# A change to a kernel

A Trainium2 kernel in Tile. Each change is traced through the code before it is run; then its result is given, and at the end why.

## The inputs

From the reference program:

~~~python
kernel_name = 'mk_flamingo_gated_d1_seqx_r2_4d1db9'
~~~

The reference program's inputs, by name, type and shape:

~~~text
x: float32 [8, 512, 512]
ctx_1024: float32 [8, 512, 512]
g_xattn: float32 [1]
g_ffn: float32 [1]
L0_xattn_Wq: float32 [512, 512]
L0_xattn_bq: float32 [512]
L0_xattn_Wk: float32 [512, 512]
L0_xattn_bk: float32 [512]
L0_xattn_Wv: float32 [512, 512]
L0_xattn_bv: float32 [512]
L0_xattn_Wo: float32 [512, 512]
L0_xattn_bo: float32 [512]
L0_ffn_Wr: float32 [512, 8]
L0_ffn_br: float32 [8]
L0_ffn_W1: float32 [8, 512, 2048]
L0_ffn_b1: float32 [8, 2048]
L0_ffn_W2: float32 [8, 2048, 512]
L0_ffn_b2: float32 [8, 512]
~~~

## The kernel

This version passes the check below.

~~~python
from contextlib import ExitStack
import concourse.bass as bass
import concourse.tile as tile
from concourse import mybir
from concourse.masks import make_identity
from concourse._compat import with_exitstack
F32 = mybir.dt.float32
BF16 = mybir.dt.bfloat16
I32 = mybir.dt.int32
AF = mybir.ActivationFunctionType
ALU = mybir.AluOpType
AX = mybir.AxisListType
PSUM = bass.MemoryType.PSUM
DRAM = bass.MemoryType.DRAM
P = 128
B, S, D = 8, 512, 512
NH, HD = 16, 32
QH = P // HD
DC = D // P
TT = S // P
NT = B * TT
E, HID = 8, 2048
HC = HID // P
CAP = 615
CH = 308
C2 = 2 * CH
NST = 5
COLS = [min(P, C2 - s * P) for s in range(NST)]
BL = 32
LB = [c // DC for c in COLS]
ROWS = [P, P, P, P, 112]
SPARE = NST * P
EPS = 1e-5
SCALE = 1.0 / float(HD) ** 0.5
BITS = 30
LEVEL = 3
NC = (1 << LEVEL) - 1
NONE = 1024
@with_exitstack
def gated_block(ctx: ExitStack, tc: tile.TileContext, a: dict, out: bass.AP):
    nc = tc.nc
    const = ctx.enter_context(tc.tile_pool(name="const", bufs=1))
    keep = ctx.enter_context(tc.tile_pool(name="keep", bufs=1))
    dram = ctx.enter_context(tc.tile_pool(name="dram", bufs=1, space=DRAM))
    ident = const.tile([P, P], F32, name="ident")
    make_identity(nc, ident)
    nhalf = const.tile([P, 1], F32, name="nhalf")
    nc.gpsimd.memset(nhalf, -0.5)
    def rows_of(ap, n, name):
        t = const.tile([P, n], F32, name=name)
        nc.sync.dma_start(out=t, in_=ap.partition_broadcast(P))
        return t
    logits = keep.tile([P, NT, E], F32, name="logits")
    probs_e = keep.tile([P, NT, E], F32, name="probs_e")
    gate = keep.tile([P, NT, E], F32, name="gate")
    xn_rows = dram.tile([B * S + SPARE, D + E], F32, name="xn_rows")
    tg_x = rows_of(a["g_xattn"], 1, "tg_x")
    nc.scalar.activation(tg_x, tg_x, AF.Tanh)
    tg_f = rows_of(a["g_ffn"], 1, "tg_f")
    nc.scalar.activation(tg_f, tg_f, AF.Tanh)
    br_c = const.tile([P, 1], F32, name="br_c")
    wr = const.tile([P, DC, HD], F32, name="wr")
    for t in (br_c, wr):
        nc.gpsimd.memset(t, 0.0)
    def iota(name, shape, pattern, base=0, per_row=0, dt=F32):
        t = const.tile(shape, dt, name=name)
        nc.gpsimd.iota(
            t, pattern, base=base, channel_multiplier=per_row, allow_small_or_imprecise_dtypes=True
        )
        return t
    e_m8 = iota("e_m8", [P, E], [[1, E]], base=-E)
    e_m16 = iota("e_m16", [P, E], [[1, E]], base=-2 * E)
    lane = iota("lane", [P, P], [[1, P]])
    row_no = iota("row_no", [P, 1], [[0, 1]], per_row=1)
    tile_no = iota("tile_no", [P, NST], [[1, NST]])
    tok_tile = iota("tok_tile", [P, NT], [[1, NT]])
    spare = iota("spare", [P, NST], [[P, NST]], base=B * S, per_row=1)
    at_r = iota("at_r", [P, P], [[0, P]], per_row=1, dt=I32)
    at_c = iota("at_c", [P, P], [[1, P]], dt=I32)
    behind = const.tile([P, P], BF16, name="behind")
    nc.vector.tensor_tensor(behind, at_r, at_c, ALU.is_ge)
    nc.vector.tensor_scalar(behind, behind, -1.0, None, ALU.mult)
    all_p = const.tile([P, P], BF16, name="all_p")
    nc.gpsimd.memset(all_p, 1.0)
    ones = const.tile([P, NT], F32, name="ones")
    nc.gpsimd.memset(ones, 1.0)
    steps = iota("steps", [P, NC], [[1, NC]], base=1, dt=I32)
    none = const.tile([P, D + E], F32, name="none")
    nc.gpsimd.memset(none, 0.0)
    def late_loads():
        for j in range(TT):
            nc.sync.dma_start(out=br_c[j * HD : j * HD + E, :], in_=a["br"].rearrange("(e o) -> e o", o=1))
        nc.sync.dma_start(out=wr[:, :, :E], in_=a["Wr"].rearrange("(c p) e -> p c e", p=P))
        for s in range(NST):
            r = slice(B * S + s * P, B * S + (s + 1) * P)
            nc.sync.dma_start(out=xn_rows[r, :], in_=none)
            nc.sync.dma_start(out=out[r, :], in_=none[:, :D])
    chosen = {}
    def choose_max(pool, b):
        mx = pool.tile([P, TT], F32, tag="mx", name="mx")
        lg = logits[:, b * TT : (b + 1) * TT, :]
        nc.vector.tensor_reduce(mx, lg, AX.X, ALU.max)
        pr = probs_e[:, b * TT : (b + 1) * TT, :]
        nc.vector.tensor_tensor(pr, lg, mx.unsqueeze(2).to_broadcast([P, TT, E]), ALU.subtract)
    def choose_exp(b):
        pr = probs_e[:, b * TT : (b + 1) * TT, :]
        nc.scalar.activation(pr, pr, AF.Exp)
    def choose_probs(pool, b):
        pr = probs_e[:, b * TT : (b + 1) * TT, :]
        sm = pool.tile([P, TT], F32, tag="sm", name="sm")
        nc.vector.tensor_reduce(sm, pr, AX.X, ALU.add)
        nc.vector.reciprocal(sm, sm)
        nc.vector.tensor_tensor(pr, pr, sm.unsqueeze(2).to_broadcast([P, TT, E]), ALU.mult)
        weight = pool.tile([P, TT, E], F32, tag="weight", name="weight")
        nc.gpsimd.tensor_scalar(weight, pr, tg_f, None, ALU.mult)
        nc.sync.dma_start(
            out=xn_rows[b * S : (b + 1) * S, D:].rearrange("(j p) e -> p j e", p=P), in_=weight
        )
    def choose_largest(pool, b, k):
        shape = [P, TT, E]
        p = probs_e[:, b * TT : (b + 1) * TT, :]
        if k:
            rest = pool.tile(shape, F32, tag="rest", name="rest")
            nc.vector.scalar_tensor_tensor(rest, chosen[b, 0], -2.0, p, ALU.mult, ALU.add)
            p = rest
        m = pool.tile([P, TT], F32, tag="m", name="m")
        nc.vector.tensor_reduce(m, p, AX.X, ALU.max)
        oh = chosen[b, k] = pool.tile(shape, F32, tag=f"oh{k}", name=f"oh{k}")
        nc.vector.tensor_tensor(oh, p, m.unsqueeze(2).to_broadcast(shape), ALU.is_equal)
        nc.vector.scalar_tensor_tensor(
            oh, oh, -float(E), e_m8.unsqueeze(1).to_broadcast(shape), ALU.mult, ALU.add
        )
        nc.vector.tensor_reduce(m, oh, AX.X, ALU.min)
        nc.vector.tensor_tensor(
            oh, e_m16.unsqueeze(1).to_broadcast(shape), m.unsqueeze(2).to_broadcast(shape), ALU.is_equal
        )
    def choose_gates(b):
        oh0, oh1 = chosen.pop((b, 0)), chosen.pop((b, 1))
        g = gate[:, b * TT : (b + 1) * TT, :]
        nc.vector.tensor_tensor(oh0, oh0, oh1, ALU.add)
        nc.vector.tensor_tensor(g, probs_e[:, b * TT : (b + 1) * TT, :], oh0, ALU.mult)
        nc.vector.scalar_tensor_tensor(g, oh0, -1.0, g, ALU.add, ALU.add)
    with ExitStack() as at:
        wts = at.enter_context(tc.tile_pool(name="wts", bufs=1))
        acts = at.enter_context(tc.tile_pool(name="acts", bufs=2))
        probs = at.enter_context(tc.tile_pool(name="probs", bufs=2))
        small = at.enter_context(tc.tile_pool(name="small", bufs=4))
        ps_s = at.enter_context(tc.tile_pool(name="ps_s", bufs=2, space=PSUM))
        ps_t = at.enter_context(tc.tile_pool(name="ps_t", bufs=1, space=PSUM))
        ps_p = at.enter_context(tc.tile_pool(name="ps_p", bufs=1, space=PSUM))
        ps_o = at.enter_context(tc.tile_pool(name="ps_o", bufs=2, space=PSUM))
        x_in, ctx_t, xn_t, q_t, k_t, v_s, o_t = {}, {}, {}, {}, {}, {}, {}
        w = {}
        def load_w(n, first=0, end=D):
            if first == 0:
                w[n] = wts.tile([P, DC, D], F32, name=f"w{n}")
            o = slice(first, end)
            nc.sync.dma_start(
                out=w[n][:, :, o], in_=a[f"W{n}_t"][:, o].rearrange("(c p) o -> p c o", p=P)
            )
        def load_ctx(b, parts=1):
            ctx_t[b] = acts.tile([P, DC, S], F32, tag="ctx_t", name=f"ctx_t{b}")
            src = a["ctx_t"][b].rearrange("(c p) s -> p c s", p=P)
            n = DC // parts
            for i in range(parts):
                r = slice(i * n, (i + 1) * n)
                nc.sync.dma_start(out=ctx_t[b][:, r, :], in_=src[:, r, :])
        def load_x(b, j, use):
            t = acts.tile([P, D], F32, tag=f"x_{use}", name=f"x_{use}", bufs=2 + 2 * use)
            nc.sync.dma_start(out=t, in_=a["x"][b, j * P : (j + 1) * P, :])
            x_in[use, b, j] = t
        def load_bias(n):
            t = wts.tile([P, DC], F32, name=f"b{n}")
            nc.sync.dma_start(out=t, in_=a[f"b{n}_t"])
            return t
        stat = {}
        def norm_stats(key, src):
            mv = small.tile([P, 2], F32, name="mv")
            st = small.tile([P, 6], F32, name="bnst")
            nc.vector.bn_stats(st, src)
            nc.vector.bn_aggr(mv, st)
            rstd = small.tile([P, 1], F32, name="rstd")
            nc.vector.tensor_scalar(rstd, mv[:, 1:2], EPS, None, ALU.add)
            nc.gpsimd.tensor_tensor(rstd, rstd, nhalf, ALU.pow)
            stat[key] = (src, mv, rstd)
        def norm_apply(key):
            src, mv, rstd = stat.pop(key)
            xn = probs.tile([P, D], F32, tag="xn", name="xn", bufs=3)
            nc.vector.tensor_scalar(xn, src, mv[:, 0:1], rstd, ALU.subtract, ALU.mult)
            return xn
        def turned(src):
            pt = ps_t.tile([P, DC, P], F32, tag="pt", name="pt")
            for c in range(DC):
                nc.tensor.transpose(pt[:, c, :], src[:, c * P : (c + 1) * P], ident)
            return pt
        rows_n = {}
        def ln1_stats(b, j):
            norm_stats((1, b, j), x_in.pop((1, b, j)))
        def ln1_apply(b, j):
            rows_n[1, b, j] = norm_apply((1, b, j))
        def ln1_turn(b, j):
            if j == 0:
                xn_t[b] = acts.tile([P, DC, S], F32, tag="xn_t", name=f"xn_t{b}")
            pt = turned(rows_n.pop((1, b, j)))
            nc.scalar.copy(xn_t[b][:, :, j * P : (j + 1) * P], pt)
        def ln2_stats(b, j):
            norm_stats((2, b, j), x_in[2, b, j])
        def ln2_apply(b, j):
            t = b * TT + j
            xn = norm_apply((2, b, j))
            nc.sync.dma_start(out=out[t * P : (t + 1) * P, :], in_=x_in.pop((2, b, j)))
            nc.sync.dma_start(out=xn_rows[t * P : (t + 1) * P, :D], in_=xn)
            rows_n[2, b, j] = xn
        def ln2_turn(b, j):
            if j == 0:
                rows_n[3, b] = probs.tile([P, DC, TT, P], F32, tag="xn2_t", name="xn2_t", bufs=1)
            pt = turned(rows_n.pop((2, b, j)))
            nc.scalar.copy(rows_n[3, b][:, :, j, :], pt)
        def route(b):
            xt = rows_n.pop((3, b))
            pl = ps_t.tile([P, S], F32, tag="pt", name="pl")[:, :P]
            for c in range(DC):
                for j in range(TT):
                    nc.tensor.matmul(
                        pl[j * HD : (j + 1) * HD, :],
                        lhsT=wr[:, c, :],
                        rhs=xt[:, c, j, :],
                        start=(c == 0),
                        stop=(c == DC - 1),
                    )
            lt = small.tile([P, P], F32, name="lt", bufs=1)
            nc.scalar.activation(lt, pl, AF.Identity, bias=br_c)
            rows_n[4, b] = lt
        def route_turn(b):
            pl = ps_t.tile([P, S], F32, tag="pt", name="pl_t")[:, :P]
            nc.tensor.transpose(pl, rows_n.pop((4, b)), ident)
            nc.vector.tensor_copy(
                logits[:, b * TT : (b + 1) * TT, :], pl.rearrange("p (j e) -> p j e", j=TT)[:, :, :E]
            )
        def group(lhs, rhs, ps=None):
            if ps is None:
                ps = ps_p.tile([P, S], F32, tag="pj", name="pj")
            for ic in range(DC):
                nc.tensor.matmul(ps, lhsT=lhs(ic), rhs=rhs(ic), start=(ic == 0), stop=(ic == DC - 1))
            return ps
        def cols(i):
            return slice(i * P, (i + 1) * P)
        def proj_q(b, c, ps=None):
            ps = group(lambda ic: w["q"][:, ic, cols(c)], lambda ic: xn_t[b][:, ic, :], ps)
            q_t[b, c] = acts.tile([P, S], F32, tag="q_t", name="q_t")
            nc.scalar.activation(
                q_t[b, c].rearrange("p (t j q) -> p t q j", t=TT, q=DC),
                ps.rearrange("p (t q j) -> p t q j", t=TT, q=DC),
                AF.Identity,
                bias=bq[:, c : c + 1],
                scale=SCALE,
            )
        def proj_k(b, c, ps=None):
            ps = group(lambda ic: w["k"][:, ic, cols(c)], lambda ic: ctx_t[b][:, ic, :], ps)
            k_t[b, c] = acts.tile([P, S], F32, tag="k_t", name="k_t")
            nc.scalar.activation(
                k_t[b, c].rearrange("p (g c i) -> p c g i", g=DC, c=DC),
                ps.rearrange("p (c g i) -> p c g i", g=DC, c=DC),
                AF.Identity,
                bias=bk[:, c : c + 1],
            )
        def proj_v(b, j, ps=None):
            if j == 0:
                v_s[b] = acts.tile([P, TT, D], F32, tag="v_s", name=f"v_s{b}")
            ps = group(lambda ic: ctx_t[b][:, ic, cols(j)], lambda ic: w["v"][:, ic, :], ps)
            nc.vector.tensor_tensor(v_s[b][:, j, :], ps, bv_b, ALU.add)
        def add_bo(b, j):
            x = x_in[2, b, j]
            nc.gpsimd.tensor_tensor(x, x, bo_b, ALU.add)
        def proj_o(b, j, ps=None):
            x = x_in[2, b, j]
            ps = group(lambda ic: o_t[b][:, ic, cols(j)], lambda ic: w["o"][:, ic, :], ps)
            nc.vector.scalar_tensor_tensor(x, ps, tg_x, x, ALU.mult, ALU.add)
        p_sb, laid_p, p_t, sums, values = {}, {}, {}, {}, {}
        def scores(u):
            b, c, qc = u
            if qc == 0:
                sums[b, c] = small.tile([P, TT, QH], F32, name="sums", bufs=2)
            ps = [ps_s.tile([P, 2, S], F32, tag="s", name="s") for _ in range(2)]
            for i in range(QH):
                r = slice(i * HD, (i + 1) * HD)
                nc.tensor.matmul(
                    ps[i // 2][:, i % 2, :],
                    lhsT=q_t[b, c][r, cols(qc)],
                    rhs=k_t[b, c][r, :],
                    start=True,
                    stop=True,
                )
            nm = small.tile([P, QH], F32, name="nm")
            for i in range(2):
                nc.vector.tensor_reduce(nm[:, 2 * i : 2 * i + 2], ps[i], AX.X, ALU.max, negate=True)
            return ps, nm
        def soften(u, ps, nm):
            b, c, qc = u
            pr = probs.tile([P, DC, QH, P], F32, tag="pr", name="pr")
            for i in range(QH):
                nc.scalar.activation(
                    pr[:, :, i, :],
                    ps[i // 2][:, i % 2, :].rearrange("p (g k) -> p g k", g=DC),
                    AF.Exp,
                    bias=nm[:, i : i + 1],
                    accum_out=sums[b, c][:, qc, i : i + 1],
                )
            laid_p[u] = probs.tile([P, DC, QH, P], F32, tag="laid_p", name="laid_p")
            for g in (0, 2, 1, 3):
                (nc.sync if g < 2 else nc.scalar).dma_start(
                    out=laid_p[u][g * BL : (g + 1) * BL].rearrange("p q h k -> p (q h k)"),
                    in_=pr[:, g].rearrange("p h k -> p (h k)"),
                )
        def turn_heads(u, heads):
            if heads[0] == 0:
                p_t[u] = probs.tile([P, QH, TT, P], F32, tag="p_t", name="p_t")
            for i in heads:
                nc.vector.transpose(
                    p_t[u][:, i].rearrange("p c (q j) -> p q c j", q=DC),
                    laid_p[u][:, :, i].rearrange("p q (c i) -> p q c i", c=DC),
                )
        def weighted(u):
            b, c, qc = u
            if qc == 0:
                values[b, c] = ps_o.tile([P, S], F32, tag="po", name="po")
            pt = p_t.pop(u)
            for kc in range(TT):
                for i in range(QH):
                    h = QH * c + i
                    nc.tensor.matmul(
                        values[b, c][i * HD : (i + 1) * HD, cols(qc)],
                        lhsT=v_s[b][:, kc, h * HD : (h + 1) * HD],
                        rhs=pt[:, i, kc, :],
                        start=(kc == 0),
                        stop=(kc == TT - 1),
                    )
        def over_sums(b, c):
            rc = small.tile([P, TT, QH], F32, name="rc", bufs=2)
            nc.vector.reciprocal(rc, sums.pop((b, c)))
            wide = small.tile([P, TT, QH, HD], F32, name="wide", bufs=1)
            nc.gpsimd.tensor_copy(wide, rc.unsqueeze(3).to_broadcast([P, TT, QH, HD]))
            return wide
        def divide(b, c, wide):
            if c == 0:
                o_t[b] = acts.tile([P, DC, S], F32, tag="o_t", name=f"o_t{b}")
            pt = ps_t.tile([P, TT, P], F32, tag="pt", name="pt_r")
            for qc in range(TT):
                nc.tensor.transpose(pt[:, qc, :], wide[:, qc, :, :].rearrange("p h d -> p (h d)"), ident)
            over = probs.tile([P, S], F32, tag="over", name="over", bufs=1)
            nc.scalar.copy(
                over.rearrange("p (t q j) -> p t q j", t=TT, q=DC),
                pt.rearrange("p t (j q) -> p t q j", q=DC),
            )
            nc.vector.tensor_tensor(o_t[b][:, c, :], values.pop((b, c)), over, ALU.mult)
        pre, main, more = {}, {}, {}
        def put(table, b, t, f, *args):
            n = b * DC * TT + t
            assert n < B * DC * TT
            table.setdefault(n, []).append((f, *args))
        def put_ln2(b, when, b_at, j, t):
            put(more, b_at, t - 4, add_bo, b, j)
            put(main, b_at, t, proj_o, b, j)
            put(pre, b_at, t + 1, ln2_stats, b, j)
            put(pre, b_at, t + 2, ln2_apply, b, j)
            put(more, b_at, t + 3, ln2_turn, b, j)
            if j == TT - 1:
                put(more, b_at, when[0], route, b)
                put(more, b_at, when[1], route_turn, b)
                put(pre, b_at, when[2], choose_max, small, b)
                put(more, b_at, when[2], choose_exp, b)
                put(pre, b_at, when[3], choose_probs, small, b)
                if len(when) > 4:
                    put(pre, b_at, when[4], choose_largest, small, b, 0)
                    put(pre, b_at, when[5], choose_largest, small, b, 1)
                    put(pre, b_at, when[6], choose_gates, b)
        for b in range(B):
            for c in range(DC):
                t = c * TT
                if b * DC + c + 1 < B * DC:
                    put(main, b, t, proj_q, *divmod(b * DC + c + 1, DC))
                    put(main, b, t + 1, proj_k, *divmod(b * DC + c + 1, DC))
                if b + 1 < B:
                    put(main, b, t + 2, proj_v, b + 1, c)
                    if b:
                        put_ln2(b - 1, (19, 21, 22, 23, 25, 26, 27), b, c, t + 3)
            if b + 1 < B:
                for j, at_t in enumerate(((1, 2, 3), (2, 4, 5), (3, 6, 7), (9, 10, 11))):
                    put(pre, b, at_t[0], ln1_stats, b + 1, j)
                    put(pre, b, at_t[1], ln1_apply, b + 1, j)
                    put(more, b, at_t[2], ln1_turn, b + 1, j)
        for j, t in enumerate((2, 3, 6, 7)):
            put_ln2(B - 2, (11, 13, 14, 15), B - 1, j, t)
        for j in range(TT):
            put(more, B - 1, 12 + j, add_bo, B - 1, j)
        def loads(b, c, qc):
            if (c, qc) == (2, 2) and b + 2 < B:
                load_ctx(b + 2, DC)
            if qc == 0:
                if b + 1 < B and c == 0:
                    for j in range(2, TT):
                        load_x(b + 1, j, 1)
                if b + 2 < B and c == 3:
                    for j in range(2):
                        load_x(b + 2, j, 1)
                if c == DC - 1:
                    for j in range({B - 1: TT, B - 2: 2}.get(b, 1)):
                        load_x(b, j, 2)
                elif b == B - 1 and c == 0:
                    load_x(b - 1, 2, 2)
                    load_x(b - 1, 3, 2)
                elif 0 < b < B - 1:
                    load_x(b - 1, c + 1, 2)
        with tc.manual_schedule():
            bk = load_bias("k")
            bq = load_bias("q")
            load_w("k", 0, P)
            load_ctx(0, DC)
            bv_b = wts.tile([P, D], F32, name="bv_b")
            nc.sync.dma_start(out=bv_b, in_=a["bv"].partition_broadcast(P))
            load_w("v")
            for j in range(TT):
                load_x(0, j, 1)
            load_w("q", 0, P)
            load_w("k", P, D)
            load_w("q", P, D)
            load_ctx(1)
            for j in range(2):
                load_x(1, j, 1)
            load_w("o")
            bo_b = wts.tile([P, D], F32, name="bo_b")
            nc.sync.dma_start(out=bo_b, in_=a["bo"].partition_broadcast(P))
            late_loads()
            nc.gpsimd.tensor_scalar(bq, bq, SCALE, None, ALU.mult)
            def other():
                return ps_o.tile([P, S], F32, tag="po", name="pj_o")
            proj_k(0, 0)
            ln1_stats(0, 0)
            ln1_stats(0, 1)
            ln1_apply(0, 0)
            ln1_stats(0, 2)
            ln1_apply(0, 1)
            proj_v(0, 0, other())
            ln1_stats(0, 3)
            ln1_apply(0, 2)
            proj_v(0, 1)
            ln1_turn(0, 0)
            ln1_apply(0, 3)
            for j in range(1, TT):
                ln1_turn(0, j)
            proj_q(0, 0, other())
            units = [(b, c, qc) for b in range(B) for c in range(DC) for qc in range(TT)]
            soften(units[0], *scores(units[0]))
            proj_v(0, 2)
            proj_v(0, 3, other())
            nc.gpsimd.tensor_scalar(bo_b, bo_b, tg_x, None, ALU.mult)
            last = B - 1
            for n in range(len(units) + 2):
                if n < len(units):
                    loads(*units[n])
                done = units[n - 1] if 0 < n <= len(units) else None
                if done:
                    turn_heads(done, (0, 1))
                nxt = units[n + 1] if n + 1 < len(units) else None
                if nxt:
                    ps, nm = scores(nxt)
                for f, *args in pre.pop(n, ()):
                    f(*args)
                of = units[n - 2] if n > 1 else None
                if of:
                    weighted(of)
                    if of[2] == TT - 1:
                        wide = over_sums(*of[:2])
                if nxt:
                    soften(nxt, ps, nm)
                if done:
                    turn_heads(done, (2, 3))
                    laid_p.pop(done)
                if n == len(units):
                    choose_largest(small, last - 1, 0)
                    choose_largest(small, last - 1, 1)
                    choose_gates(last - 1)
                for f, *args in main.pop(n, ()):
                    f(*args)
                if of and of[2] == TT - 1:
                    divide(*of[:2], wide)
                for f, *args in more.pop(n, ()):
                    f(*args)
            assert not pre and not main and not more
            banks = [ps_s.tile([P, 2, S], F32, tag="s", name="s_o")[:, 0, :] for _ in range(2)]
            banks.append(ps_p.tile([P, S], F32, tag="pj", name="pj"))
            banks.append(ps_o.tile([P, S], F32, tag="po", name="po"))
            def project(j):
                proj_o(last, j, banks[j])
                ln2_stats(last, j)
                ln2_apply(last, j)
            project(0)
            project(1)
            project(2)
            ln2_turn(last, 0)
            project(3)
            for j in range(1, TT):
                ln2_turn(last, j)
            route(last)
            route_turn(last)
            choose_max(small, last)
            choose_exp(last)
            choose_probs(small, last)
            choose_largest(small, last, 0)
            choose_largest(small, last, 1)
            choose_gates(last)
            nc.scalar.activation(small.tile([P, 1], F32, name="idle"), tg_f, AF.Silu)
    rt = ctx.enter_context(tc.tile_pool(name="rt", bufs=1))
    hot = ctx.enter_context(tc.tile_pool(name="hot", bufs=2))
    wp = ctx.enter_context(tc.tile_pool(name="wp", bufs=1))
    ps_h = ctx.enter_context(tc.tile_pool(name="ps_h", bufs=6, space=PSUM))
    ps_x = ctx.enter_context(tc.tile_pool(name="ps_x", bufs=2, space=PSUM))
    tt, stt, ts = nc.vector.tensor_tensor, nc.vector.scalar_tensor_tensor, nc.vector.tensor_scalar
    tt_g = nc.gpsimd.tensor_tensor
    def rtile(name, shape, dt=F32):
        return rt.tile(shape, dt, name=name)
    b1 = rtile("b1", [P, E * HC])
    nc.sync.dma_start(out=b1, in_=a["b1_t"])
    b2 = rtile("b2", [P, E * DC])
    nc.sync.dma_start(out=b2, in_=a["b2_t"])
    NP = HC // 2
    def sums_of(a11, a12, a21, a22, s1, s2, s4):
        tt_g(s1, a21, a22, ALU.add)
        tt_g(s2, s1, a11, ALU.subtract)
        tt_g(a21, a11, a21, ALU.subtract)
        tt_g(s4, a12, s2, ALU.subtract)
    w1, s1w = {}, {}
    def load_w1(e, i):
        t = wp.tile([P, DC, 2, P], F32, tag="w1", name="w1", bufs=4)
        for g in range(2):
            c0 = (i + g * NP) * P
            nc.sync.dma_start(
                out=t[:, :, g, :], in_=a["W1"][e, :, c0 : c0 + P].rearrange("(c p) h -> p c h", p=P)
            )
        w1[e, i] = t
    def sum_w1(e, i):
        t = w1[e, i]
        s = wp.tile([P, 3, 2, P], F32, tag="s1w", name="s1w", bufs=2)
        sums_of(t[:, 0:2, 0, :], t[:, 2:4, 0, :], t[:, 0:2, 1, :], t[:, 2:4, 1, :], s[:, 0], s[:, 1], s[:, 2])
        s1w[e, i] = s
    w2, s2w = {}, {}
    def load_w2(e, m, k, g, bufs):
        t = wp.tile([P, NP, P], F32, tag=f"w2_{k}{g}", name=f"w2_{k}{g}", bufs=bufs)
        r, c0 = slice(k * NP * P, (k + 1) * NP * P), (m + g * DC // 2) * P
        nc.sync.dma_start(out=t, in_=a["W2"][e, r, c0 : c0 + P].rearrange("(c p) d -> p c d", p=P))
        w2[e, m, k, g] = t
    def sum_w2(e, m):
        a = [w2[e, m, k, g] for g in range(2) for k in range(2)]
        s2w[e, m] = [wp.tile([P, NP, P], F32, tag=f"s2w{i}", name=f"s2w{i}") for i in range(3)]
        for i in range(0, NP, 2):
            sums_of(*(t[:, i : i + 2] for t in (*a, *s2w[e, m])))
    slots = rtile("slots", [P, E, NST], I32)
    found = {}
    def candidates(e):
        thr = hot.tile([P, 1], I32, tag="thr", name="thr", bufs=4)
        nc.vector.memset(thr, 0)
        cand = hot.tile([P, NC], I32, tag="cand", name="cand")
        ts(cand, steps, BITS - LEVEL, None, ALU.logical_shift_left)
        found[e] = (BITS - LEVEL, thr, cand, None)
        count(e)
    def count(e):
        shift, thr, cand, _ = found[e]
        mask = hot.tile([P, NC, NT], BF16, tag="mask", name="mask")
        tt(
            mask,
            gate[:, :, e].unsqueeze(1).to_broadcast([P, NC, NT]),
            cand.bitcast(F32).unsqueeze(2).to_broadcast([P, NC, NT]),
            ALU.is_ge,
        )
        cnt = hot.tile([P, NC], BF16, tag="cnt", name="cnt")
        with nc.allow_low_precision(reason="whole numbers up to 32"):
            nc.vector.tensor_reduce(cnt, mask, AX.X, ALU.add)
        found[e] = (shift, thr, cand, cnt)
    def narrow(e):
        shift, thr, _, cnt = found[e]
        ps = ps_x.tile([P, NC], F32, tag="x", name="cnt_ps")
        nc.tensor.matmul(ps, lhsT=all_p, rhs=cnt, start=True, stop=True)
        if shift:
            ahead = hot.tile([P, NC], I32, tag="ahead", name="ahead")
            ts(ahead, steps, shift - LEVEL, None, ALU.logical_shift_left)
            tt(ahead, ahead, thr.to_broadcast([P, NC]), ALU.bitwise_or)
        reach = hot.tile([P, NC], F32, tag="reach", name="reach")
        part = hot.tile([P, 1], F32, tag="part", name="part")
        ts(reach, ps, float(CAP), None, ALU.is_ge, ALU.add, accum_out=part)
        bits = hot.tile([P, 1], I32, tag="bits", name="bits")
        ts(bits, part, float(1 << shift), None, ALU.mult)
        if shift:
            cand = hot.tile([P, NC], I32, tag="cand", name="cand")
            tt(cand, ahead, bits.to_broadcast([P, NC]), ALU.bitwise_or)
        nxt = hot.tile([P, 1], I32, tag="thr", name="thr", bufs=4)
        found[e] = nxt
        if shift:
            found[e] = (shift - LEVEL, nxt, cand, None)
            count(e)
        tt(nxt, thr, bits, ALU.bitwise_or)
    hi_lo, kept = {}, {}
    def above(e):
        thr = found[e].bitcast(F32)
        kept[e] = hot.tile([P, 2, NT], BF16, tag="kept", name="kept")
        ts(kept[e][:, 0], gate[:, :, e], thr, None, ALU.is_gt)
        ts(kept[e][:, 1], gate[:, :, e], thr, None, ALU.is_equal)
    def places(e):
        k = kept.pop(e)
        flat = k.rearrange("p i u -> p (i u)")
        ps = ps_x.tile([P, 2, 2, NT], F32, tag="x", name="rank_ps")
        nc.tensor.matmul(ps[:, 0].rearrange("p i u -> p (i u)"), lhsT=all_p, rhs=flat, start=True, stop=True)
        nc.tensor.matmul(ps[:, 1].rearrange("p i u -> p (i u)"), lhsT=behind, rhs=flat, start=True, stop=True)
        run = hot.tile([P, 2, NT], F32, tag="run", name="run")
        for i in range(2):
            nc.vector.tensor_tensor_scan(run[:, i], ones, ps[:, 0, i], 0.0, ALU.mult, ALU.add)
        n = hot.tile([P, 2], F32, tag="n", name="n")
        ts(n[:, 0:1], run[:, 0, NT - 1 :], -1.0, float(CAP), ALU.mult, ALU.add)
        ts(n[:, 1:2], run[:, 0, NT - 1 :], -float(NONE), None, ALU.add)
        tt(run, run, ps[:, 1], ALU.add)
        place = hot.tile([P, 2, NT], F32, tag="place", name="place")
        stt(place[:, 0], run[:, 0], -float(NONE), k[:, 0], ALU.add, ALU.mult)
        stt(place[:, 1], run[:, 1], n[:, 0:1], k[:, 1], ALU.is_lt, ALU.mult)
        stt(place[:, 1], run[:, 1], n[:, 1:2], place[:, 1], ALU.add, ALU.mult)
        pos = hot.tile([P, NT], I32, tag="pos", name="pos")
        stt(pos, place[:, 0], float(NONE), place[:, 1], ALU.add, ALU.add)
        hl = hi_lo[e] = hot.tile([P, 2, NT], I32, tag="hi_lo", name="hi_lo")
        ts(hl[:, 0], pos, 7, None, ALU.logical_shift_right)
        ts(hl[:, 1], pos, P - 1, None, ALU.bitwise_and)
    by_tile, by_lane, slot_ps = {}, {}, {}
    step = NT // 4
    def one_hot(e, g):
        u0 = g * step
        if g == 0:
            bt = by_tile[e] = hot.tile([P, 3, NT, NST], BF16, tag="by_tile", name="by_tile")
            shape = [P, NT, NST]
            tt(
                bt[:, 0],
                hi_lo[e][:, 0].unsqueeze(2).to_broadcast(shape),
                tile_no.unsqueeze(1).to_broadcast(shape),
                ALU.is_equal,
            )
            tt(bt[:, 1], bt[:, 0], tok_tile.unsqueeze(2).to_broadcast(shape), ALU.mult)
            ts(bt[:, 2], bt[:, 0], row_no, None, ALU.mult)
        by_lane[e, g] = hot.tile([P, step, P], BF16, tag="by_lane", name="by_lane")
        tt(
            by_lane[e, g],
            hi_lo[e][:, 1, u0 : u0 + step].unsqueeze(2).to_broadcast([P, step, P]),
            lane.unsqueeze(1).to_broadcast([P, step, P]),
            ALU.is_equal,
        )
    def slot_tokens(e, g):
        u0 = g * step
        if g == 0:
            slot_ps[e] = ps_h.tile([P, 3, NST], F32, tag="ps", name="slot_ps")
        bt, bl, ps = by_tile[e], by_lane.pop((e, g)), slot_ps[e]
        for j in range(step):
            nc.tensor.matmul(
                ps,
                lhsT=bl[:, j, :],
                rhs=bt[:, :, u0 + j, :],
                start=(g == 0 and j == 0),
                stop=(g == 3 and j == step - 1),
            )
        if g == 3:
            at = hot.tile([P, 3, NST], F32, tag="at", name="at")
            nc.vector.tensor_copy(at, ps)
            tok = hot.tile([P, NST], F32, tag="tok", name="tok")
            stt(tok, at[:, 1, :], float(P), at[:, 2, :], ALU.mult, ALU.add)
            tt(tok, tok, spare, ALU.add)
            tt(at[:, 0, :], at[:, 0, :], spare, ALU.mult)
            tt(slots[:, e, :], tok, at[:, 0, :], ALU.subtract)
    ex = None
    xg, xg_t, tg, gates, o_t, h = {}, {}, {}, {}, {}, {}
    lhalf, rhalf = slice(0, CH), slice(CH, C2)
    def gather(e):
        xg[e] = []
        for s in range(NST):
            t = ex.tile([P, D + E], F32, tag="xg", name="xg", bufs=NST)
            nc.gpsimd.indirect_dma_start(
                out=t,
                out_offset=None,
                in_=xn_rows[:, :],
                in_offset=bass.IndirectOffsetOnAxis(ap=slots[:, e, s : s + 1], axis=0),
            )
            xg[e].append(t)
    laid, rows_out = {}, {}
    def lay_in(e, s):
        t = laid[e, s] = ex.tile([P, D], F32, tag="laid", name="laid", bufs=3)
        for g in range(DC):
            nc.sync.dma_start(out=t[g * BL : (g + 1) * BL, :], in_=xg[e][s][:, g * P : (g + 1) * P])
    def turn_laid(e, s):
        if s == 0:
            xg_t[e] = ex.tile([P, DC, C2 + DC * 2], F32, tag="xg_t", name="xg_t")
            gates[e] = ex.tile([P, NST], F32, tag="gates", name="gates", bufs=2)
        t = laid.pop((e, s)).rearrange("p (q i c) -> p c q i", q=DC, c=DC)
        if LB[s] == BL:
            to = xg_t[e][:, :, s * P : (s + 1) * P].rearrange("p c (q j) -> p c q j", q=DC)
            nc.vector.transpose(to, t)
        else:
            for q in range(DC):
                j0 = s * P + q * LB[s]
                nc.vector.transpose(xg_t[e][:, :, j0 : j0 + BL], t[:, :, q, :])
        nc.gpsimd.tensor_copy(gates[e][:, s : s + 1], xg[e][s][:, D + e : D + e + 1])
    def lay_out(e, s):
        t = ex.tile([P, D], F32, tag="laid", name="laid", bufs=3)
        to = t.rearrange("p (q c i) -> p q c i", q=DC, c=DC)
        if LB[s] == BL:
            nc.vector.transpose(to, o_t[e][:, :, s * P : (s + 1) * P].rearrange("p c (q j) -> p q c j", q=DC))
        else:
            for q in range(DC):
                j0 = s * P + q * LB[s]
                nc.vector.transpose(to[:, q], o_t[e][:, :, j0 : j0 + BL])
        m = ROWS[s]
        rows_out[e, s] = ex.tile([P, D], F32, tag="eo", name="eo", bufs=3)
        for g in range(DC):
            nc.sync.dma_start(
                out=rows_out[e, s][:m, g * P : (g + 1) * P], in_=t[g * BL : g * BL + m // DC, :]
            )
    last_gates = rtile("last_gates", [P, NST])
    last_slots = rtile("last_slots", [P, NST], I32)
    def in_order(e):
        for to, of in ((last_gates, gates[e]), (last_slots, slots[:, e, :])):
            for s, n in ((slice(0, NST - 1), BL), (slice(NST - 1, NST), LB[-1])):
                for q in range(DC):
                    nc.sync.dma_start(out=to[q * n : (q + 1) * n, s], in_=of[q : n * DC : DC, s])
            r = slice(COLS[-1], ROWS[-1])
            nc.sync.dma_start(out=to[r, NST - 1 :], in_=of[r, NST - 1 :])
    def put_laid(e, s):
        m = ROWS[s]
        eo = rows_out.pop((e, s))
        nc.scalar.activation(eo[:m, :], eo[:m, :], AF.Copy, scale=gates[e][:m, s : s + 1])
        put(e, s, eo, slots[:, e, :])
    def turn(e, s):
        if s == 0:
            xg_t[e] = ex.tile([P, DC, C2 + DC * 2], F32, tag="xg_t", name="xg_t")
            gates[e] = ex.tile([P, NST], F32, tag="gates", name="gates", bufs=2)
        t, m = xg[e][s], COLS[s]
        pt = ps_x.tile([P, DC, P], F32, tag="x", name="pt_x")
        rows = t[:m, :D].rearrange("p (i c) -> p c i", c=DC)
        for c in range(DC):
            nc.tensor.transpose(pt[:, c, :m], rows[:, c], ident[:m, :m])
        to = xg_t[e][:, :, s * P : s * P + m].rearrange("p c (q j) -> p c q j", q=DC)
        (nc.scalar.copy if e == 0 and s == 3 else nc.vector.tensor_copy)(
            to, pt[:, :, :m].rearrange("p c (j q) -> p c q j", q=DC)
        )
        m = ROWS[s]
        nc.gpsimd.tensor_copy(gates[e][:m, s : s + 1], t[:m, D + e : D + e + 1])
    def sums_t(b11, b12, b21, b22, t1, t2, t4):
        tt(t1, b12, b11, ALU.subtract)
        tt(t2, b22, t1, ALU.subtract)
        tt(b12, b22, b12, ALU.subtract)
        tt(t4, b21, t2, ALU.subtract)
    def sum_x(e):
        x = xg_t[e]
        t = tg[e] = ex.tile([P, 3, 2, CH], F32, tag="tg", name="tg")
        sums_t(x[:, 0:2, lhalf], x[:, 0:2, rhalf], x[:, 2:4, lhalf], x[:, 2:4, rhalf], t[:, 0], t[:, 1], t[:, 2])
    def product(lhs, rhs, ps=None, middle=None):
        onto = ps is not None
        if not onto:
            ps = ps_h.tile([P, CH], F32, tag="ps", name="ps")
        n = len(lhs)
        for k in range(n):
            if middle and k == n // 2:
                middle()
            nc.tensor.matmul(
                ps,
                lhsT=lhs[k],
                rhs=rhs[k],
                start=(k == 0 and not onto),
                stop=(k == n - 1),
                skip_group_check=onto,
            )
        return ps
    def temp(name, bufs=2):
        return ex.tile([P, CH], F32, tag=name, name=name, bufs=bufs)
    def up(e, i, hook):
        w, s, x = w1.pop((e, i)), s1w.pop((e, i)), xg_t[e]
        k0, k1 = range(2), range(2, 4)
        if i == 0:
            h[e] = {}
        hh = h[e]
        def silu(q, g, src):
            hh[q, i] = ex.tile([P, CH], F32, tag=f"h{q}_{i}", name=f"h{q}_{i}")
            j = e * HC + i + g * NP
            nc.scalar.activation(hh[q, i], src, AF.Silu, bias=b1[:, j : j + 1])
        p1 = product([w[:, k, 0, :] for k in k0], [x[:, k, lhalf] for k in k0])
        p1s = temp("p1s")
        nc.scalar.copy(p1s, p1)
        p2 = product([w[:, k, 0, :] for k in k1], [x[:, k, lhalf] for k in k1])
        c11 = temp("c", 3)
        tt(c11, p2, p1s, ALU.add)
        def go_on():
            silu("11", 0, c11)
            hook(1)
        first = e == 0 and i == 0
        if first:
            go_on()
        def third():
            return product([s[:, 2, k, :] for k in k0], [x[:, k, rhalf] for k in k1])
        def fifth():
            return product([s[:, 0, k, :] for k in k0], [t[:, 0, k, :] for k in k0])
        t = tg[e]
        if first:
            p3, p5 = third(), fifth()
        product([s[:, 1, k, :] for k in k0], [t[:, 1, k, :] for k in k0], p1)
        u2 = temp("u2")
        nc.scalar.copy(u2, p1)
        if not first:
            go_on()
            p5 = fifth()
        v = temp("u4")
        tt(v, p5, u2, ALU.add)
        product([w[:, k, 1, :] for k in k0], [x[:, k, rhalf] for k in k0], p1)
        u3 = temp("u3")
        nc.scalar.copy(u3, p1)
        c22 = temp("c", 3)
        tt(c22, p5, u3, ALU.add)
        silu("22", 1, c22)
        if not first:
            p3 = third()
        c12 = temp("c", 3)
        tt(c12, p3, v, ALU.add)
        silu("12", 0, c12)
        hook(3)
        product([w[:, k, 1, :] for k in k1], [t[:, 2, k, :] for k in k0], p1)
        silu("21", 1, p1)
    def sum_h(e, i):
        hh = h[e]
        for q in ("t1", "t2", "t4"):
            hh[q, i] = ex.tile([P, CH], F32, tag=f"h{q}_{i}", name=f"h{q}_{i}")
        sums_t(*(hh[q, i] for q in ("11", "12", "21", "22", "t1", "t2", "t4")))
    def down(e, m, hook):
        hh = h[e]
        if m == 0:
            o = o_t[e] = ex.tile([P, DC, NST * P], F32, tag="o_t", name="o_t")
            nc.gpsimd.memset(o[:, :, C2 : 4 * P + ROWS[-1]], 0.0)
        o = o_t[e]
        bias = [b2[:, e * DC + j : e * DC + j + 1] for j in (m, m + DC // 2)]
        s1, s2, s4 = s2w.pop((e, m))
        blocks = {key: w2.pop((e, m, *key)) for key in ((0, 0), (1, 0), (0, 1), (1, 1))}
        nxt = (e, 1) if m == 0 else (e + 1, 0)
        more = nxt[0] < E
        done = []
        def middle():
            hook(len(done) - 0.5)
        def prod(lhs, q, ps=None, part=middle):
            ps = product([lhs[:, i, :] for i in range(NP)], [hh[q, i] for i in range(NP)], ps, part)
            done.append(q)
            return ps
        def load(k, g, bufs):
            if more:
                load_w2(*nxt, k, g, bufs)
        load(0, 1, 2)
        load(1, 1, 2)
        p1 = prod(blocks[0, 0], "11")
        p1s = temp("p1s")
        nc.scalar.copy(p1s, p1)
        load(0, 0, 1)
        hook(0)
        p2 = prod(blocks[1, 0], "21")
        stt(o[:, m, lhalf], p2, bias[0], p1s, ALU.add, ALU.add)
        load(1, 0, 1)
        hook(1)
        prod(s2, "t2", p1)
        u2 = temp("u2")
        nc.scalar.copy(u2, p1)
        hook(2)
        p5 = prod(s1, "t1")
        v = temp("u4")
        tt(v, p5, u2, ALU.add)
        hook(3)
        prod(blocks[0, 1], "12", p1)
        u3 = temp("u3")
        nc.scalar.copy(u3, p1)
        stt(o[:, m + 2, rhalf], p5, bias[1], u3, ALU.add, ALU.add)
        hook(4)
        def third(part=middle):
            p3 = prod(s4, "22", None, part)
            stt(o[:, m, rhalf], p3, bias[0], v, ALU.add, ALU.add)
        if more or m == 0:
            third()
            if more:
                sum_w2(*nxt)
            hook(5)
        prod(blocks[1, 1], "t4", p1)
        nc.scalar.activation(o[:, m + 2, lhalf], p1, AF.Identity, bias=bias[1])
        if more or m == 0:
            hook(6)
        else:
            return third
    scattered = []
    def put_rows(e, s):
        m = ROWS[s]
        pt = ps_x.tile([P, D], F32, tag="x", name="pt_o")
        for c in range(DC):
            nc.tensor.transpose(pt[:m, c * P : (c + 1) * P], o_t[e][:, c, s * P : s * P + m], ident)
        eo = ex.tile([P, D], F32, tag="eo", name="eo", bufs=3)
        nc.scalar.activation(
            eo[:m, :].rearrange("p (g c i) -> p c g i", g=DC, c=DC),
            pt[:m, :].rearrange("p (c g i) -> p c g i", g=DC, c=DC),
            AF.Copy,
            scale=last_gates[:m, s : s + 1],
        )
        put(e, s, eo, last_slots)
    def put(e, s, eo, to):
        m = ROWS[s]
        put = nc.gpsimd.indirect_dma_start(
            out=out[:, :],
            out_offset=bass.IndirectOffsetOnAxis(ap=to[:m, s : s + 1], axis=0),
            in_=eo[:m, :],
            in_offset=None,
            compute_op=ALU.add,
        ).ins
        if e == E - 1:
            for other in scattered:
                tc.declare_no_dep(put, other, reason="other rows")
            scattered.append(put)
    with tc.manual_schedule():
        load_w1(0, 0)
        load_w1(0, 1)
        for k, g in ((0, 1), (1, 1), (0, 0), (1, 0)):
            load_w2(0, 0, k, g, 1 + g)
        load_w1(0, 2)
        ex = ctx.enter_context(tc.tile_pool(name="ex", bufs=1))
        candidates(0)
        for _ in range(BITS // LEVEL):
            narrow(0)
        above(0)
        places(0)
        one_hot(0, 0)
        for g in range(4):
            if g < 3:
                one_hot(0, g + 1)
            slot_tokens(0, g)
        gather(0)
        idle = ps_h.tile([P, P], F32, tag="ps", name="idle")
        def busy(n):
            for _ in range(n):
                nc.tensor.matmul(idle, lhsT=ident, rhs=ident, start=True, stop=True)
        busy(20)
        sum_w1(0, 0)
        for s in range(3):
            turn(0, s)
            busy(4)
        def routing(e):
            yield lambda: candidates(e)
            for _ in range(BITS // LEVEL - 1):
                yield lambda: narrow(e)
            yield lambda: (narrow(e), above(e))
            yield lambda: places(e)
            for g in range(4):
                yield lambda g=g: (one_hot(e, g), g and slot_tokens(e, g - 1))
            yield lambda: (slot_tokens(e, 3), gather(e))
        left = [step for e in range(1, E) for step in routing(e)]
        def route_on():
            if left:
                left.pop(0)()
        for e in range(E):
            def in_up(i, n):
                if n == 3:
                    if e and 0 < i <= NST:
                        put_laid(e - 1, i - 1)
                    if e == 0 or i > 1:
                        route_on()
                    return
                if e == 0 and i in (2, 4, 6):
                    route_on()
                if i and i < NP:
                    sum_h(e, i - 1)
                if i + 3 < NP:
                    load_w1(e, i + 3)
                if 0 < i < NP - 1:
                    sum_w1(e, i + 1)
                if e and i < NST:
                    lay_out(e - 1, i)
                if e == 0 and i == 0:
                    turn(0, 3)
                    turn(0, 4)
                    sum_x(0)
                    sum_w1(0, 1)
                if e == 0 and i == 5:
                    sum_w2(0, 0)
                if e == E - 1 and i == NP - 1:
                    in_order(e)
            def in_down(m, n):
                if e == E - 1 and m == 1:
                    return
                if m == 0 and (n >= 0 if n % 1 == 0 else e == 0 and n < 0) or m == 1 and n in range(5):
                    route_on()
                if n % 1:
                    return
                if m == 0 and n == 0:
                    sum_h(e, NP - 1)
                if e + 1 < E:
                    if m == 0 and n in (2, 4, 6):
                        load_w1(e + 1, n // 2 - 1)
                    if m == 0 and n == 6:
                        for s in range(3):
                            lay_in(e + 1, s)
                    if m == 1:
                        for s in ((0, 1), (2,), (3, 4), (), (), (), ())[n]:
                            turn_laid(e + 1, s)
                        if n == 0:
                            lay_in(e + 1, 3)
                            lay_in(e + 1, 4)
                        if n == 3:
                            sum_x(e + 1)
                        if n in (1, 3):
                            sum_w1(e + 1, n // 2)
            for i in range(NP):
                up(e, i, lambda n: in_up(i, n))
            for m in range(2):
                right_half = down(e, m, lambda n: in_down(m, n))
    right_half(lambda: [put_rows(E - 1, s) for s in range(CH // P)])
    for s in range(CH // P, NST):
        put_rows(E - 1, s)
def kernel(**inputs):
    import numpy as np
    import concourse.bacc as bacc
    from concourse.bass_utils import run_bass_kernel_spmd as run
    g = {k.removeprefix("L0_xattn_").removeprefix("L0_ffn_"): np.asarray(v) for k, v in inputs.items()}
    def chunks(v, axis, *parts):
        a, b = v.shape[:axis], v.shape[axis + 1 :]
        return v.reshape(*a, *parts, *b).swapaxes(axis, axis + 1).reshape(v.shape)
    arrays = {
        "x": g["x"],
        "ctx_t": g["ctx_1024"].transpose(0, 2, 1),
        "g_xattn": g["g_xattn"],
        "g_ffn": g["g_ffn"],
        **{f"W{n}_t": g[f"W{n}"].T for n in "qkvo"},
        "bq_t": g["bq"].reshape(DC, P).T,
        "bk_t": g["bk"].reshape(DC, P).T,
        "bv": g["bv"],
        "bo": g["bo"],
        "Wr": g["Wr"],
        "br": g["br"],
        "W1": chunks(g["W1"], 1, P, DC),
        "b1_t": g["b1"].reshape(E * HC, P).T,
        "W2": chunks(g["W2"], 2, DC, DC, BL),
        "b2_t": chunks(g["b2"], 1, DC, DC, BL).reshape(E * DC, P).T,
    }
    arrays = {f"in_{k}": np.ascontiguousarray(v) for k, v in arrays.items()}
    nc = bacc.Bacc("TRN2", target_bir_lowering=False, num_devices=1)
    aps = {
        k.removeprefix("in_"): nc.dram_tensor(k, v.shape, mybir.dt.from_np(v.dtype), kind="ExternalInput").ap()
        for k, v in arrays.items()
    }
    out = nc.dram_tensor("out_x", (B * S + SPARE, D), F32, kind="ExternalOutput").ap()
    with tile.TileContext(nc) as tc:
        gated_block(tc, aps, out)
    r = run(nc, [arrays], core_ids=[0])
    return r.results[0]["out_x"][: B * S].reshape(B, S, D)
~~~

## The check

Each version is built for the chip and then run in the instruction-level simulator with its race detector on. The run must end, and the outputs must be finite and agree with the reference within bounds. A version can fail by a data race, a semaphore race, a deadlock, NaN or inf, wrong values, a read of memory that it has not written, or a refusal by the build. The simulator fills memory that was never written with NaN and refuses most reads of bytes that still belong to an earlier tile. Tile gives a tile its slot at its first write; tiles of one tag take their slots in the order in which the code first writes them, while other ready work may be reordered; a deadlock over slots is found when the kernel is built.

## Change 1, to the kernel above

~~~diff
--- before.py
+++ after.py
@@ -16,6 +16,7 @@
 B, S, D = 8, 512, 512
 NH, HD = 16, 32
 QH = P // HD
+VH = 2
 DC = D // P
 TT = S // P
 NT = B * TT
@@ -297,29 +298,38 @@
             return ps, nm
         def soften(u, ps, nm):
             b, c, qc = u
-            pr = probs.tile([P, DC, QH, P], F32, tag="pr", name="pr")
+            pr = probs.tile([P, DC, VH, P], F32, tag="pr", name="pr")
             for i in range(QH):
+                to, of = pr[:, :, i, :] if i < VH else None, ps[i // 2][:, i % 2, :]
+                if i < VH:
+                    of = of.rearrange("p (g k) -> p g k", g=DC)
+                else:
+                    p_sb[u, i] = probs.tile([P, S], F32, tag=f"pr{i}", name=f"pr{i}")
+                    to = p_sb[u, i].rearrange("p (c g k) -> p g c k", c=DC, g=DC)
+                    of = of.rearrange("p (g c k) -> p g c k", c=DC, g=DC)
                 nc.scalar.activation(
-                    pr[:, :, i, :],
-                    ps[i // 2][:, i % 2, :].rearrange("p (g k) -> p g k", g=DC),
-                    AF.Exp,
-                    bias=nm[:, i : i + 1],
-                    accum_out=sums[b, c][:, qc, i : i + 1],
+                    to, of, AF.Exp, bias=nm[:, i : i + 1], accum_out=sums[b, c][:, qc, i : i + 1]
                 )
-            laid_p[u] = probs.tile([P, DC, QH, P], F32, tag="laid_p", name="laid_p")
-            for g in (0, 2, 1, 3):
-                (nc.sync if g < 2 else nc.scalar).dma_start(
-                    out=laid_p[u][g * BL : (g + 1) * BL].rearrange("p q h k -> p (q h k)"),
-                    in_=pr[:, g].rearrange("p h k -> p (h k)"),
-                )
-        def turn_heads(u, heads):
-            if heads[0] == 0:
-                p_t[u] = probs.tile([P, QH, TT, P], F32, tag="p_t", name="p_t")
-            for i in heads:
+                if i == VH - 1:
+                    laid_p[u] = probs.tile([P, DC, VH, P], F32, tag="laid_p", name="laid_p")
+                    for g in (0, 2, 1, 3):
+                        (nc.sync if g < 2 else nc.scalar).dma_start(
+                            out=laid_p[u][g * BL : (g + 1) * BL].rearrange("p q h k -> p (q h k)"),
+                            in_=pr[:, g].rearrange("p h k -> p (h k)"),
+                        )
+        def turn_heads(u):
+            p_t[u] = probs.tile([P, QH, TT, P], F32, tag="p_t", name="p_t")
+            laid = laid_p.pop(u)
+            for i in range(VH):
                 nc.vector.transpose(
                     p_t[u][:, i].rearrange("p c (q j) -> p q c j", q=DC),
-                    laid_p[u][:, :, i].rearrange("p q (c i) -> p q c i", c=DC),
+                    laid[:, :, i].rearrange("p q (c i) -> p q c i", c=DC),
                 )
+        def turn_head(u, i):
+            pt = turned(p_sb.pop((u, i)))
+            nc.scalar.copy(
+                p_t[u][:, i].rearrange("p c (q j) -> p c q j", q=DC), pt.rearrange("p c (j q) -> p c q j", q=DC)
+            )
         def weighted(u):
             b, c, qc = u
             if qc == 0:
@@ -460,7 +470,7 @@
                     loads(*units[n])
                 done = units[n - 1] if 0 < n <= len(units) else None
                 if done:
-                    turn_heads(done, (0, 1))
+                    turn_heads(done)
                 nxt = units[n + 1] if n + 1 < len(units) else None
                 if nxt:
                     ps, nm = scores(nxt)
@@ -474,14 +484,15 @@
                 if nxt:
                     soften(nxt, ps, nm)
                 if done:
-                    turn_heads(done, (2, 3))
-                    laid_p.pop(done)
+                    turn_head(done, 2)
                 if n == len(units):
                     choose_largest(small, last - 1, 0)
                     choose_largest(small, last - 1, 1)
                     choose_gates(last - 1)
                 for f, *args in main.pop(n, ()):
                     f(*args)
+                if done:
+                    turn_head(done, 3)
                 if of and of[2] == TT - 1:
                     divide(*of[:2], wide)
                 for f, *args in more.pop(n, ()):
~~~

### Trace

1. The hunks in order.
 - `VH = 2` is a new constant.
 - `soften`: tile `pr` shrinks to `[P, DC, VH, P]`. Heads 2 and 3 write new tiles `p_sb[u, i]` `[P, S]`, tags `pr2` and `pr3`, in pool `probs` (bufs=2). `laid_p` shrinks to two heads, and its DMAs are issued after head 1.
 - `turn_heads(u)` handles heads 0 and 1 and pops `laid_p`.
 - `turn_head(u, i)`: four PE transposes into `ps_t` tag `pt` (bufs=1), then a ScalarE copy into `p_t[u][:, i]`.
 - Loop: `turn_heads(done)` stays at the top, `turn_head(done, 2)` follows `soften(nxt)`, and `turn_head(done, 3)` follows the `main` work.

2. Does the Python of `soften` parse as meant? `to, of = pr[...] if i < VH else None, ps[...]` is a pair, the conditional binding only the first member. For i = 0, 1, `of` becomes `p g k` of 4 × 128, as `to` is. For i = 2, 3, `to` is replaced before use. `p_sb` already exists as a dict, in `p_sb, laid_p, p_t, sums, values = {}, {}, {}, {}, {}`. This closes.

3. Are the values of heads 2 and 3 in the right place? `k_t` stores score column g·128+c·32+k for key c·128+g·32+k. `to` views `p_sb` as `(c g k) -> g c k`, `of` views PSUM as `(g c k) -> g c k`. Column g=1, c=2, k=5 is PSUM column 197 and lands at 2·128+32+5 = 293, which is the key number. The keys come out in natural order. The partition is 4j+q for query q·32+j. `turned` puts key 293 in `pt[37, 2, 4j+q]`. The copy takes `p c (j q) -> p c q j` to `p c (q j) -> p c q j`, so column 4j+q lands at q·32+j. `weighted` wants `pt[:, i, kc, :]` with the key in tile kc on partitions and natural queries. The layout is right.

4. Heads 0 and 1: the DMA sends `pr[:, g]` (128 × 256 elements) to 32 partitions × (4·2·128 = 1024 elements). Both sides hold 32768 elements and row 4j+q goes to (j, q). Every byte of `laid_p` that the transposes read is written. All four heads of `p_t[u]` are written before `weighted(u)`, which runs one iteration later.

5. Legality: the activation has three free dims on each side, as the existing `proj_k` activation has. The transposes read fp32 SBUF and write fp32 PSUM. ScalarE may read PSUM. Each `pt` is [P, 4, 128] fp32 = 2 KiB, one bank. The matmul groups open in `ps_p` or `ps_o` are in other banks, and every transpose stands alone, so no `has_written` state is disturbed.

6. Space: `pr` goes from 16 to 8 KiB, `pr2` and `pr3` add 2·2·2 = 8 KiB, and `laid_p` goes from 16 to 8 KiB. The total falls by 8 KiB. PSUM keeps 4+1+1+2 = 8 banks.

7. How many `p_sb` tiles of one tag are alive? Before the loop `soften(units[0])` writes `pr2` and `pr3` of unit 0. Trip n=0 softens unit 1 and has no `done`. Trip n=1 has `done` = unit 0 and `nxt` = unit 2. `soften(nxt, ps, nm)` stands before `turn_head(done, 2)`, so when unit 2 writes tag `pr2`, units 0 and 1 hold both slots and unit 0 is still unread. The same holds for `pr3`. A slot must come from readers that stand later in the code.

8. Is that alone fatal? The old `laid_p` had the same shape: unit 2's DMAs stood before `turn_heads(done, (2, 3))` of unit 0, with bufs=2. There the late reader was VectorE, whose intervening work (row maxima, statistics, the reciprocal) needed nothing later from the DMA queues. So the wait could be met across engines. A later reader is fatal only if its chain returns to the waiting engine, and that has to be followed here.

9. Head 2 at n=1. ScalarE runs heads 0 and 1 of unit 2: `pr` of unit 0 is free once its DMAs end, and `laid_p` of unit 0 is freed by `turn_heads(done)` on VectorE. Head 2 waits for the PE transposes of `p_sb[unit 0, 2]`. PE has issued `scores(unit 2)` and finds `pt` free, since the `ln1_turn(0, 3)` copy lies far behind. It transposes, and slot `pr2` is released. ScalarE completes head 2.

10. Head 3 at n=1. ScalarE's next instruction writes `p_sb[unit 2, 3]`, tag `pr3`. It waits for the read of `p_sb[unit 0, 3]`, which is PE's transposes in `turn_head(done, 3)`. Those write a new tile of tag `pt`, and `ps_t` has `bufs=1`. The slot is held by head 2's `pt`, released only after `nc.scalar.copy(p_t[u][:, i]..., pt...)`. That copy is a ScalarE instruction standing after head 3's activation, because all of `soften` precedes `turn_head(done, 2)`.
 The ring is: ACT exp head 3 → PE transposes head 3 → slot `pt` → ACT copy head 2 → (ACT order) exp head 3.

11. Can something break the ring? The Trainium skill states that the ScalarE queue is strict FIFO, so the chip does not pull the copy forward. Only the scheduler's choice of order could. The code lies within `tc.manual_schedule()`, which reads as keeping each engine's written order. Its definition is left out. If ready work were still moved ahead, the copy of head 2 would be ready and the ring would open. The `main` work between the two turns (at n=1 `proj_k(0, 1)`) does not help: its own activation also queues behind head 3.

12. A middle trip, n=20: `done` = unit 19, `nxt` = unit 21, slots held by units 19 and 20. The ring is the same. At n=127 there is no `nxt`, so the tail is free of it. The first meeting is n=1.

13. Other uses of `pt` (`divide`, `ln1_turn`, `ln2_turn`, `route`, `route_turn`) each write and evacuate in one place, so they add no second ring. In `p_t`, units n-1 and n-2 are alive in bufs=2, and unit n-3 was consumed by `weighted` in the trip before, so this closes. Races: Tile orders the cross-engine accesses by tile, and no dependency is declared away here.

14. Weighing: layouts, writes, space and legality close. The one fault is the slot ring over `pr3` and the single `pt`, met at the second trip if the written ScalarE order is kept. The forecast is a deadlock, found when the kernel is built. The remaining doubt is whether the scheduler may lift the head 2 copy over the stalled exponential.

Verdict before the run: it deadlocks (chance of passing: 32 in 100).

### Result

The version deadlocked.

~~~text
DeadlockException: Deadlock detected!
Tile pt_391 (needed by I-392, InstMatmult from kernel.py::195) is waiting for a slot of tag 'pt' (without tag= or offset=, a tile's tag is its name) of pool 'ps_t' (bufs=1); all of that tag's slots are held by pt_378.
Tile pr3_376 (needed by I-377, InstActivation from kernel.py::310) is waiting for a slot of tag 'pr3' (without tag= or offset=, a tile's tag is its name) of pool 'probs' (bufs=2); all of that tag's slots are held by pr3_300, pr3_338.
If the tiles on a line above must be live at the same time, raise bufs= for their tag or give some of them another tag.
  line 1060, in kernel: with tile.TileContext(nc) as tc:
~~~

## Trying a fix

Steps 7 and 10 found this. `pr3_376` is head 3 of unit 2, with units 0 and 1 in `pr3_300` and `pr3_338`; `pt_391` is the turn of unit 0's head 3, and `pt_378` is head 2's, whose ScalarE copy stands behind I-377. Three units need `bufs=3`; tag `pr2` has the same early writer.

~~~diff
--- before.py
+++ after.py
@@ -305,5 +305,5 @@
                     of = of.rearrange("p (g k) -> p g k", g=DC)
                 else:
-                    p_sb[u, i] = probs.tile([P, S], F32, tag=f"pr{i}", name=f"pr{i}")
+                    p_sb[u, i] = probs.tile([P, S], F32, tag=f"pr{i}", name=f"pr{i}", bufs=3)
                     to = p_sb[u, i].rearrange("p (c g k) -> p g c k", c=DC, g=DC)
                     of = of.rearrange("p (g c k) -> p g c k", c=DC, g=DC)
~~~

In trip n units n-1, n and n+1 hold the three slots, and unit n-2 was turned in the trip before, so no exponential waits for a later transpose. The copy of head 2 then runs and frees `pt` for head 3. The extra slots cost 4 KiB per partition of the 8 KiB that the change freed, and PSUM is unchanged. The layouts close by hand; the remaining risk is a second ring over `pt` that this deadlock hid. Chance of passing: 88 in 100.

The patched version passed the check.

The run confirms that a third slot ends the deadlock, and that no later ring over `pt` stops the build; the patched version was not run on a chip. The patch cures the fault and gives up 4 KiB per partition, with the change otherwise intact. The one patched line serves both tags, so no run shows whether `pr2` needed its third slot; step 9 found that it could be freed with two.

## Why change 1 failed

A slot is freed only when every access of its tile is done, and an engine that keeps its written order cannot reach a release that stands behind its own stalled write. The first half is Tile's slot rule; the second rests on ScalarE's written order, which the deadlock bore out.

Before the change `pt` had one slot too, but no exponential waited on PE to read an earlier probability tile: the late reader of `laid_p` was VectorE.

On a chip. The build stops while the instructions are being ordered, so no program exists and nothing reaches a chip.

The trace in hindsight. The forecast was right. The conclusion of step 3, that column 4j+q lands at q·32+j, holds for the code as printed. Steps 7 and 10 decided it. Step 9 separated `pr2`, which can be freed, from `pr3`, which cannot. Step 11 rested on the left-out definition of `tc.manual_schedule()`. The result settles that doubt: the head 2 copy was not lifted over the stalled exponential. The patched version keeps that order and passes, because the exponential no longer stalls there.

To carry over. When a change adds a tile whose reader on another engine must itself take a slot of another tag, list which units hold each slot at the next write, and follow the late reader's own slot to see whether its release is written behind the waiting instruction on the same engine.
